# Moving the banded attention bias of two heads per group from a PE/VectorE add to a ScalarE pre-fill of the score banks

A Trainium2 kernel in raw Bass, reviewed for correctness before it was run.

## The reference

~~~python
import numpy as np
import jax
import jax.numpy as jnp
def _softmax(x, axis=-1):
    return jax.nn.softmax(x, axis=axis)
def _gelu(x):
    return jax.nn.gelu(x, approximate=True)
def _silu(x):
    return jax.nn.silu(x)
def _sigmoid(x):
    return jax.nn.sigmoid(x)
def _layernorm(x, axis=-1, eps=1e-05):
    m = jnp.mean(x, axis=axis, keepdims=True)
    v = jnp.var(x, axis=axis, keepdims=True)
    return (x - m) / jnp.sqrt(v + eps)
def _scatter_add(tgt, idx, src, axis=0):
    return tgt.at[idx].add(src)
def _segment_sum(src, seg, n):
    return jax.ops.segment_sum(src, seg, n)
kernel_name = 'mk_seq_postln_d1_jaxref_r4_0ec9a3'
def setup_inputs(seed: int=0):
    np.random.seed(seed)
    _w = jnp.asarray
    def _L0_attn_setup():
        import jax, jax.numpy as jnp
        import numpy as np
        NUM_HEADS = 32
        MAX_BIAS_LENGTH = 256
        ROPE_BASE = 10000.0
        def _rope_cos_sin(seq_len, head_dim, dtype):
            half = head_dim // 2
            inv_freq = 1.0 / ROPE_BASE ** (jnp.arange(0, half, dtype=jnp.float32) / half)
            t = jnp.arange(seq_len, dtype=jnp.float32)
            freqs = jnp.outer(t, inv_freq)
            return (jnp.cos(freqs).astype(dtype), jnp.sin(freqs).astype(dtype))
        def _apply_rope(x, cos, sin):
            half = x.shape[-1] // 2
            x1, x2 = (x[..., :half], x[..., half:])
            c = cos[None, :, None, :]
            s = sin[None, :, None, :]
            return jnp.concatenate([x1 * c - x2 * s, x1 * s + x2 * c], axis=-1)
        key = jax.random.key(seed)
        ks = jax.random.split(key, 7)
        B, S, Dm = (2, 512, 512)
        std = 1.0 / np.sqrt(Dm)
        return {'hidden_states': jax.random.normal(ks[0], (B, S, Dm), jnp.float32), 'Wq': jax.random.normal(ks[1], (Dm, Dm), jnp.float32) * std, 'Wk': jax.random.normal(ks[2], (Dm, Dm), jnp.float32) * std, 'Wv': jax.random.normal(ks[3], (Dm, Dm), jnp.float32) * std, 'Wo': jax.random.normal(ks[4], (Dm, Dm), jnp.float32) * std, 'learnable_bias': jax.random.normal(ks[5], (NUM_HEADS, MAX_BIAS_LENGTH), jnp.float32) * 0.001, 'softmax_offset': jnp.zeros((NUM_HEADS,), jnp.float32)}
    _L0_attn_in = _L0_attn_setup()
    def _L0_ffn_setup():
        import jax, jax.numpy as jnp
        import numpy as np
        BLOCK = 32
        FP4_MAX = 6.0
        FP4_EMAX = 2.0
        def _quant_dequant_mxfp4(x):
            shape = x.shape
            xb = x.reshape(*shape[:-1], shape[-1] // BLOCK, BLOCK)
            amax = jnp.max(jnp.abs(xb), axis=-1, keepdims=True)
            exp = jnp.floor(jnp.log2(jnp.maximum(amax, jnp.finfo(x.dtype).tiny))) - FP4_EMAX
            scale = jnp.where(amax > 0, jnp.exp2(exp), jnp.ones_like(amax))
            q = jnp.clip(xb / scale, -FP4_MAX, FP4_MAX)
            aq = jnp.abs(q)
            lsb = jnp.where(aq < 2.0, 0.5, jnp.where(aq < 4.0, 1.0, 2.0))
            qr = jnp.round(q / lsb) * lsb
            return (qr * scale).reshape(shape)
        key = jax.random.key(seed)
        k1, k2, k3 = jax.random.split(key, 3)
        B, S, K, N = (4, 512, 512, 512)
        inp = jax.random.normal(k1, (B, S, K), dtype=jnp.float32)
        weight = jax.random.normal(k2, (N, K), dtype=jnp.float32) * (1.0 / np.sqrt(K))
        bias = jax.random.normal(k3, (N,), dtype=jnp.float32) * 0.02
        return {'input': inp, 'weight': weight, 'bias': bias}
    _L0_ffn_in = _L0_ffn_setup()
    _d = {'L0_attn_hidden_states': _L0_attn_in['hidden_states'], 'L0_attn_Wq': _L0_attn_in['Wq'], 'L0_attn_Wk': _L0_attn_in['Wk'], 'L0_attn_Wv': _L0_attn_in['Wv'], 'L0_attn_Wo': _L0_attn_in['Wo'], 'L0_attn_learnable_bias': _L0_attn_in['learnable_bias'], 'L0_attn_softmax_offset': _L0_attn_in['softmax_offset'], 'L0_ffn_weight': _L0_ffn_in['weight'], 'L0_ffn_bias': _L0_ffn_in['bias']}
    _x0 = _d['L0_attn_hidden_states']
    _d['L0_attn_hidden_states'] = jax.random.normal(jax.random.fold_in(jax.random.key(seed), 1), (4, 1024, 512), dtype=_x0.dtype)
    del _x0
    return _d
def reference(L0_attn_hidden_states, L0_attn_Wq, L0_attn_Wk, L0_attn_Wv, L0_attn_Wo, L0_attn_learnable_bias, L0_attn_softmax_offset, L0_ffn_weight, L0_ffn_bias):
    def _L0_attn_ref(hidden_states, Wq, Wk, Wv, Wo, learnable_bias, softmax_offset):
        import jax, jax.numpy as jnp
        import numpy as np
        NUM_HEADS = 32
        MAX_BIAS_LENGTH = 256
        ROPE_BASE = 10000.0
        def _rope_cos_sin(seq_len, head_dim, dtype):
            half = head_dim // 2
            inv_freq = 1.0 / ROPE_BASE ** (jnp.arange(0, half, dtype=jnp.float32) / half)
            t = jnp.arange(seq_len, dtype=jnp.float32)
            freqs = jnp.outer(t, inv_freq)
            return (jnp.cos(freqs).astype(dtype), jnp.sin(freqs).astype(dtype))
        def _apply_rope(x, cos, sin):
            half = x.shape[-1] // 2
            x1, x2 = (x[..., :half], x[..., half:])
            c = cos[None, :, None, :]
            s = sin[None, :, None, :]
            return jnp.concatenate([x1 * c - x2 * s, x1 * s + x2 * c], axis=-1)
        B, S, Dm = hidden_states.shape
        H = NUM_HEADS
        D = Dm // H
        scale = D ** (-0.5)
        q = (hidden_states @ Wq.T).reshape(B, S, H, D)
        k = (hidden_states @ Wk.T).reshape(B, S, H, D)
        v = (hidden_states @ Wv.T).reshape(B, S, H, D)
        cos, sin = _rope_cos_sin(S, D, q.dtype)
        q = _apply_rope(q, cos, sin)
        k = _apply_rope(k, cos, sin)
        q = q.transpose(0, 2, 1, 3)
        k = k.transpose(0, 2, 1, 3)
        v = v.transpose(0, 2, 1, 3)
        scores = jnp.einsum('bhid,bhjd->bhij', q, k) * scale
        i = jnp.arange(S)[:, None]
        j = jnp.arange(S)[None, :]
        diag = i - j
        causal = diag >= 0
        in_band = causal & (diag < MAX_BIAS_LENGTH)
        bias = jnp.where(in_band, learnable_bias[:, jnp.clip(diag, 0, MAX_BIAS_LENGTH - 1)], 0.0)
        scores = scores + bias[None]
        scores = jnp.where(causal[None, None], scores, -jnp.inf)
        off = softmax_offset[None, :, None]
        m = jnp.maximum(jnp.max(scores, axis=-1), off)
        p = jnp.exp(scores - m[..., None])
        denom = jnp.sum(p, axis=-1) + jnp.exp(off - m)
        out = jnp.einsum('bhij,bhjd->bhid', p, v) / denom[..., None]
        out = out.transpose(0, 2, 1, 3).reshape(B, S, Dm)
        return out @ Wo.T
    def _L0_ffn_ref(input, weight, bias):
        import jax, jax.numpy as jnp
        import numpy as np
        BLOCK = 32
        FP4_MAX = 6.0
        FP4_EMAX = 2.0
        def _quant_dequant_mxfp4(x):
            shape = x.shape
            xb = x.reshape(*shape[:-1], shape[-1] // BLOCK, BLOCK)
            amax = jnp.max(jnp.abs(xb), axis=-1, keepdims=True)
            exp = jnp.floor(jnp.log2(jnp.maximum(amax, jnp.finfo(x.dtype).tiny))) - FP4_EMAX
            scale = jnp.where(amax > 0, jnp.exp2(exp), jnp.ones_like(amax))
            q = jnp.clip(xb / scale, -FP4_MAX, FP4_MAX)
            aq = jnp.abs(q)
            lsb = jnp.where(aq < 2.0, 0.5, jnp.where(aq < 4.0, 1.0, 2.0))
            qr = jnp.round(q / lsb) * lsb
            return (qr * scale).reshape(shape)
        orig_shape = input.shape
        a = _quant_dequant_mxfp4(input.reshape(-1, orig_shape[-1]))
        w = _quant_dequant_mxfp4(weight)
        out = jnp.einsum('mk,nk->mn', a, w) + bias
        return out.reshape(*orig_shape[:-1], weight.shape[0])
    x = L0_attn_hidden_states
    x = _layernorm(x + _L0_attn_ref(x, L0_attn_Wq, L0_attn_Wk, L0_attn_Wv, L0_attn_Wo, L0_attn_learnable_bias, L0_attn_softmax_offset), axis=-1)
    x = _layernorm(x + _L0_ffn_ref(x, L0_ffn_weight, L0_ffn_bias), axis=-1)
    return x
_drawn_inputs = setup_inputs
def setup_inputs(seed=0):
    import zlib
    import numpy as np
    out = dict(_drawn_inputs(seed))
    spreads = {'L0_attn_softmax_offset': (0.0, 2.0)}
    factors = {'L0_attn_learnable_bias': 175.54, 'L0_ffn_bias': 4.037}
    for name, (base, spread) in spreads.items():
        noise = np.random.default_rng([zlib.crc32(name.encode()), seed]).standard_normal(out[name].shape)
        drawn = base * np.exp(spread * noise) if base else spread * noise
        out[name] = jnp.asarray(drawn.astype(out[name].dtype))
    for name, factor in factors.items():
        out[name] = (out[name] * factor).astype(out[name].dtype)
    return out
~~~

## The kernel before

This version passed the check below.

Parts that the change does not touch are left out, as marked.

~~~python
from contextlib import ExitStack
import numpy as np
import concourse.bass as bass
from concourse import mybir
FP32 = mybir.dt.float32
FP32R = mybir.dt.float32r
BF16 = mybir.dt.bfloat16
I32 = mybir.dt.int32
ALU = mybir.AluOpType
ACT = mybir.ActivationFunctionType
AX = mybir.AxisListType
P = 128
B, S, DM = 4, 1024, 512
H, D = 32, 16
HALF = D // 2
BIAS = 256
HG = 4
G = H // HG
TOK = B * S
NK = DM // P
CH = 512
NCH = S // CH
NB = S // P
BAND = 3 * P
EXT = 512
PARTS = 3
STACK = 6 * D
ROWS = STACK + PARTS
VW = 2 * D
NEG = -1.0e30
LOWEST = -3.0e38
EPS = 1.0e-5
QBLK = 32
TINY = 2.0 ** -124
Q_PART = (0, 0, 0, 1, 1, 2)
K_DMAS = ((0, 3), (3, 2), (5, 1))
TILES = [(c, J) for c in range(NCH) for J in range(4 * (c + 1))]
NT = len(TILES)
NU = 2 * NT
T_OF_CHUNK = (4, NT)
def tile_cols(T):
    c, J = TILES[T]
    i0 = max(P * J, CH * c)
    return c, J, i0, CH * (c + 1) - i0
def band_cols(T):
    c, J, i0, w = tile_cols(T)
    b0 = i0 - P * J
    return b0, max(0, min(BAND - b0, w))
BANDED = [T for T in range(NT) if band_cols(T)[1]]
NBAND = len(BANDED)
# ... lines 51 to 60 left out
MAX_UNITS = max_units()
NMU = len(MAX_UNITS)
NM = HG * NMU
AHEAD = 2
SPREAD = 22
# ... lines 66 to 68 left out
PV_LEFT, EVAC_LEFT, OT_LEFT = 1, 1, 4
EVAC_0, OT_0, MT_LEFT = 9, 13, 1
RING = 3
FIRST_STEPS = AHEAD * (NM + 1)
# ... lines 73 to 90 left out
RING_ORDER = (ring_order(False), ring_order(True))
PER_GROUP = len(RING_ORDER[0])
assert PER_GROUP % RING == 0
ALL_USES = FIRST_STEPS + (G - 1) * PER_GROUP + len(RING_ORDER[1])
# ... lines 95 to 106 left out
FIRST = 8
# ... lines 108 to 111 left out
LEAD = 4
# ... lines 113 to 126 left out
def build(nc, hT, h, wqT, wkT, wvT, woT, bias, bias_rev, offset, wff, bff, cos, sin, out):
    ctx = ExitStack()
    with ctx:
        def sb(name, shape, dt=FP32):
            return ctx.enter_context(nc.sbuf_tensor(name, shape, dt))
        def sem(name):
            return ctx.enter_context(nc.semaphore(name))
        def dram(name, shape, dt):
            return nc.dram_tensor(name, shape, dt).ap()
        q_parts = dram("q_parts", [PARTS, D, H, TOK], BF16)
        k_parts = dram("k_parts", [PARTS, D, H, TOK], BF16)
        v_dram = dram("v_dram", [TOK, H * VW], FP32)
        ext_q_dram = dram("ext_q_dram", [H, EXT], FP32)
        ext_k_dram = dram("ext_k_dram", [H, EXT], FP32)
        attn = sb("attn", [P, TOK // P, DM])
        q_stack = sb("q_stack", [P, 4, HG, S], BF16)
        k_stack = sb("k_stack", [P, 4, HG, S], BF16)
        probs = sb("probs", [P, 3, HG, CH])
        v_sb = sb("v_sb", [P, 2, NB, HG * VW])
        bias_q = sb("bias_q", [P, HG, BAND])
        bias_k = sb("bias_k", [P, 2, BAND])
        bias_r = sb("bias_r", [P, 2, 2, HG - 1, BAND], FP32R)
        o_sb = sb("o_sb", [P, 2, CH])
        junk = sb("junk", [P, RING, BAND], BF16)
        work = sb("work", [P, 4, CH])
        ident = sb("ident", [P, P])
        ident16 = sb("ident16", [P, P], BF16)
        ident_r = sb("ident_r", [P, P], FP32R)
        off = sb("off", [P, H])
        neg_off = sb("neg_off", [P, H])
        mx = sb("mx", [P, 2, HG, NB, 3])
        neg_max = sb("neg_max", [P, HG * NB])
        shift = sb("shift", [P, HG * NB])
        off_shift = sb("off_shift", [P, 2, HG * NB])
# ... lines 161 to 166 left out
        ext_q = work[0:H, 1, :]
        bias_in = work[:, :, :].rearrange("p a t -> p (a t)")[:, 0:HG * BAND].rearrange("p (h c) -> p h c", h=HG)
        w_sb = attn[:, 0:12, :].rearrange("p (w k) n -> p w k n", w=3)
        hT_sb = attn[:, 12:20, :].rearrange("p (c k) t -> p c k t", c=2)
# ... lines 171 to 181 left out
        ps = ctx.enter_context(nc.psum_tensor("ps", [P, 8, CH], FP32))
# ... lines 183 to 211 left out
        NQ = DM // QBLK
        amax = sb("amax", [P, 4 * NQ])
        scale4 = sb("scale4", [P, 4 * NQ])
        pow2 = sb("pow2", [P, 4 * NQ])
        qscale = sb("qscale", [P, 4 * NQ])
        qinv = sb("qinv", [P, 4 * NQ])
        stats = sb("stats", [P, 2, W3, 6])
        mv = sb("mv", [P, 2, 2, W3, 2])
        std = sb("std", [P, 2, 2, W3])
        rstd = sb("rstd", [P, 2, 2, W3])
        nmr = sb("nmr", [P, 2, 2, W3])
        eps = sb("eps", [P, 1])
        ps_y = ps[:, 2:4, :]
        ps_a = ps[:, 4, :].bitcast(BF16).rearrange("p (w n) -> p w n", w=W3)
        ps_z = ps[:, 6:8, :]
        ps_w = ps[:, 5, :].bitcast(BF16)
        ps_at = ps[:, 0:2, :]
        sp_passed = sem("sp_passed")
        dve_passed = sem("dve_passed")
        ident_set = sem("ident_set")
        ident_ready = sem("ident_ready")
        ones_set = sem("ones_set")
        off_loaded = sem("off_loaded")
        neg_off_ready = sem("neg_off_ready")
        ext_zeroed = sem("ext_zeroed")
        ext_loaded = sem("ext_loaded")
        ext_stored = sem("ext_stored")
        w_loaded = [sem(f"w_loaded{i}") for i in range(3)]
        rope_loaded = sem("rope_loaded")
        hT_loaded = [sem(f"hT_loaded{i}") for i in range(2)]
        proj_done = sem("proj_done")
        raw_ready = sem("raw_ready")
        raw_read_dve = sem("raw_read_dve")
        sin_ready = sem("sin_ready")
        rot_ready = sem("rot_ready")
        rot_hi = sem("rot_hi")
        rest_ready = sem("rest_ready")
        rot_mid = sem("rot_mid")
        rot_lo = sem("rot_lo")
        parts_stored = [sem(f"parts_stored{i}") for i in range(4)]
        v_ready = sem("v_ready")
        v_stored = [sem(f"v_stored{i}") for i in range(2)]
        stack_loaded = [sem(f"stack_loaded{i}") for i in range(4)]
        shift_loaded = [sem(f"shift_loaded{i}") for i in range(4)]
        v_loaded = [sem(f"v_loaded{i}") for i in range(2)]
        bias_q_loaded = [sem(f"bias_q_loaded{i}") for i in range(HG)]
        bias_in_loaded = sem("bias_in_loaded")
        bias_split = sem("bias_split")
        last_head_scored = sem("last_head_scored")
        biased = sem("biased")
        ring_filled = sem("ring_filled")
        ring_read = sem("ring_read")
        shift_steps = sem("shift_steps")
        off_shift_ready = sem("off_shift_ready")
        e_off_ready = sem("e_off_ready")
        shift_split = sem("shift_split")
        scored = sem("scored")
        exp_done = sem("exp_done")
        pv_done = sem("pv_done")
        o_copied = sem("o_copied")
        den_steps = sem("den_steps")
        wo_loaded = sem("wo_loaded")
# ... lines 274 to 309 left out
        def _(sp):
# ... lines 311 to 346 left out
            def skewed(vectors, head, heads):
                return bass.AP(tensor=vectors.tensor, offset=head * EXT,
                               ap=[[1, P], [EXT, heads], [1, BAND]])
            def load_bias_q(g, hl):
                sp.dma_start(bias_q[:, hl:hl + 1, :], skewed(ext_q_dram, g * HG + hl, 1))\
                    .then_inc(bias_q_loaded[hl], 16)
            def load_bias_k(g):
                sp.dma_start(bias_in, skewed(ext_k_dram, g * HG, HG)).then_inc(bias_in_loaded, 16)
            def load_shift(n, buf):
                wait_then_address(shift_split, n + 1)
# ... lines 357 to 401 left out
            def phase2(g, last):
                for b in range(B):
                    n = g * B + b
                    more = not (last and b >= B - AHEAD)
                    wait_then_address(scored, FIRST + n * NU)
                    if not (last and b >= 1):
                        gs, bs = ahead(g, b, 3)
                        load_stack(gs, bs, bs)
                    if b == 1 and not last:
                        wait_then_address(bias_split, 3 * (g + 1))
                        load_bias_k(g + 1)
                    if not (last and b == B - 1):
                        wait_then_address(pv_done, FIRST + n * NT)
                        gv, bv = ahead(g, b, 1)
                        load_v(gv, bv, bv % 2)
                    if b == 1 and not last:
                        for hl in range(HG):
                            wait_then_address(ring_read, Use(g, b, (hl + 1) * NMU - 1, last).before + 1)
                            load_bias_q(g + 1, hl)
                    if more:
                        load_shift(n + 2, (b + 2) % B)
            loop_and_peel(sp, G, phase2)
            sp.wait_ge(scored, FIRST + 30 * NU)
            sp.dma_start(wo_sb, woT.rearrange("(k p) n -> p k n", p=P)).then_inc(wo_loaded, 16)
            sp.dma_start(wff_sb, wff.rearrange("(k p) n -> p k n", p=P)).then_inc(wff_loaded, 16)
            sp.wait_ge(ring_read, ALL_USES)
            sp.dma_start(bff_sb, bff.partition_broadcast(P)).then_inc(bff_loaded, 16)
            def load_h(t):
                sp.dma_start(h_in[t.par],
                             h[bass.ds(t.s * W3 * P, W3 * P), :].rearrange("(w p) n -> p w n", p=P))\
                    .then_inc(h_loaded[t.par], 16)
            sp.wait_ge(scored, FIRST + 31 * NU)
            load_h(Step3(0, 0))
            load_h(Step3(0, 1))
# ... lines 436 to 448 left out
        def _(pe):
            start_counters(pe, [scored, pv_done])
            def wait_bank(b, k):
                done = k // 24 * 8 + k % 24 // 3 + 1
                pe.wait_ge(v_ready if k % 3 == 2 else raw_ready, FIRST + b * 8 + done)
            def phase1(b, last):
                for c in range(NCH):
                    pe.wait_ge(hT_loaded[c], (b + 1) * 16)
                    for i in range(12):
# ... lines 458 to 462 left out
                        for kt in range(NK):
# ... lines 464 to 470 left out
                            mm = pe.matmul(ps[:, bank, :], lhsT, rhs, start=(kt == 0), stop=(kt == NK - 1))
                        mm.then_inc(proj_done, 1)
            loop_and_peel(pe, B, phase1)
            pe.wait_ge(raw_ready, FIRST + 32)
# ... lines 475 to 477 left out
            def wait_use(use):
                if not isinstance(use.before, int) or use.before >= RING:
                    pe.wait_ge(ring_read, use.before - RING + 1)
            def maxima(g, b, ks, use_of):
                for k in ks:
                    I, c0, c1 = MAX_UNITS[k % NMU]
                    hl = k // NMU
                    if k == 0:
                        pe.wait_ge(stack_loaded[b], 16 * 9 * (g + 1))
                    use = use_of(k)
                    wait_use(use)
                    pe.matmul(ps_ring[:, use.bank, 0:c1 - c0], q_stack[0:STACK, b, hl, I * P:(I + 1) * P],
                              k_stack[0:STACK, b, hl, c0:c1], start=True, stop=True).then_inc(ring_filled, 1)
            def scores(g, b, n, u, between):
                c, J, i0, w = tile_cols(u // 2)
                if u == 0:
                    pe.wait_ge(shift_loaded[b], 16 * PARTS * (g + 1))
                    pe.wait_ge(bias_split, 3 * (g + 1))
                pe.wait_ge(exp_done, slot_free(n * NU + u, 2))
                b0, bw = band_cols(u // 2)
                for hh in ((1, 0) if u % 2 else (0, 1)):
                    hl = 2 * (u % 2) + hh
                    on_pe = bw and hl < HG - 1
                    mm = pe.matmul(ps_s[:, u % 2, hh, 0:w], k_stack[0:ROWS, b, hl, J * P:(J + 1) * P],
                                   q_stack[0:ROWS, b, hl, i0:i0 + w], start=True, stop=not on_pe)
                    if on_pe:
                        for s in range(2):
                            rhs = bias_r[:, bass.ds(g % 2, 1), s, hl, b0:b0 + bw].rearrange("p a c -> p (a c)")
                            mm = pe.matmul(ps_s[:, u % 2, hh, 0:bw], ident_r[:, :], rhs,
                                           start=False, stop=(s == 1))
                    if hl == HG - 1:
                        mm.then_inc(last_head_scored, 1)
                    if hh == u % 2:
                        between()
                mm.then_inc(scored, 1)
            def pv(g, b, n, T):
                c, J, i0, w = tile_cols(T)
                pe.wait_ge(exp_done, FIRST + n * NU + 2 * T + 2)
                if T == 0:
                    pe.wait_ge(v_loaded[b % 2], 16 * (g * 2 + b // 2 + 1))
                if J == 0:
                    pe.wait_ge(o_copied, FIRST + n * 2 + c)
                for hl in range(HG):
                    mm = pe.matmul(ps_o[VW * hl:VW * (hl + 1), i0 - CH * c:CH],
                                   v_sb[:, b % 2, J, VW * hl:VW * (hl + 1)], probs[:, T % 3, hl, 0:w],
                                   start=(J == 0), stop=(T + 1 in T_OF_CHUNK))
                mm.then_inc(pv_done, 1)
            def transpose_out(g, b, n, c, last):
                pe.wait_ge(o_copied, FIRST + n * 2 + c + 1)
                use = Use(g, b, f"O{c}", last)
                wait_use(use)
                for i in range(4):
                    mm = pe.transpose(ps_ring[:, use.bank, i * P:(i + 1) * P],
                                      o_sb[:, c, i * P:(i + 1) * P], ident[:, :])
                mm.then_inc(ring_filled, 1)
            def transpose_shift(n, use):
                pe.wait_ge(shift_steps, 4 * n + 2)
# ... lines 535 to 566 left out
            loop_and_peel(pe, G, phase2)
            pe.wait_ge(exp_done, FIRST + 32 * NU)
            pe.wait_ge(ring_read, ALL_USES)
            pe.wait_ge(wo_loaded, 16)
            def transpose_weight():
                pe.wait_ge(wq_steps, 24)
                for kt in range(NK):
                    if kt:
                        pe.wait_ge(wq_copied, kt)
                    for nt in range(NK):
                        mm = pe.transpose(ps_w[:, nt * P:(nt + 1) * P], wq_nat[:, nt, kt * P:(kt + 1) * P],
                                          ident16[:, :])
                    mm.then_inc(wq_t, 1)
                pe.wait_ge(wq_copied, NK)
            def transpose_attn(s, par):
                pe.wait_ge(at_copied, s + 1)
                pe.wait_ge(at_evac, FIRST + s)
                for w in range(W3):
                    for kt in range(NK):
                        mm = pe.transpose(ps_at[:, w, kt * P:(kt + 1) * P],
                                          at_in[par][:, w, kt * P:(kt + 1) * P], ident[:, :])
                mm.then_inc(at_t, 1)
            def out_projection(s, par):
                pe.wait_ge(at_evac, FIRST + s + 1)
                pe.wait_ge(y_read, FIRST + s)
                for w in range(W3):
                    for kt in range(NK):
                        mm = pe.matmul(ps_y[:, w, :], at_T[par][:, w, kt * P:(kt + 1) * P], wo_sb[:, kt, :],
                                       start=(kt == 0), stop=(kt == NK - 1))
                mm.then_inc(y_done, 1)
            def transpose_quantised(s, par):
                pe.wait_ge(a_ready, FIRST + s + 1)
                pe.wait_ge(a_evac, FIRST + s)
                for w in range(W3):
                    for kt in range(NK):
                        mm = pe.transpose(ps_a[:, w, kt * P:(kt + 1) * P], aq[par][:, w, kt * P:(kt + 1) * P],
                                          ident16[:, :])
                mm.then_inc(a_t, 1)
            def linear(s, par):
                pe.wait_ge(a_evac, FIRST + s + 1)
                pe.wait_ge(z_read, FIRST + s)
                for w in range(W3):
                    for kt in range(NK):
                        mm = pe.matmul(ps_z[:, w, :], aq_T[par][:, w, kt * P:(kt + 1) * P], wq_T[:, kt, :],
                                       start=(kt == 0), stop=(kt == NK - 1))
                mm.then_inc(z_done, 1)
            def iteration(at):
                for work, t in ((transpose_attn, at(4)), (out_projection, at(4)),
# ... lines 615 to 619 left out
        def _(act):
            start_counters(act, [raw_ready, v_ready, exp_done, o_copied, at_evac, a_evac, out_ready])
            def phase1(b, last):
                def take_up(pair):
# ... lines 624 to 629 left out
                    if k % 8 < 7:
                        act.activation(raw[:, q % 2, :, :], ps[:, k % 8:k % 8 + 2, :], ACT.Copy,
                                       scale=scale).then_inc(raw_ready, 1)
                    else:
                        act.activation(raw[:, q % 2, 0, :], ps[:, 7, :], ACT.Copy, scale=scale)
                        act.activation(raw[:, q % 2, 1, :], ps[:, 0, :], ACT.Copy,
                                       scale=scale).then_inc(raw_ready, 1)
                    act.wait_ge(proj_done, b * 24 + k + 3)
                    act.wait_ge(v_stored[q % 2], FIRST + b * 4 * 16 + (pair // 2) * 16)
                    act.activation(v_out[:, q % 2, :, 0:D],
                                   ps[:, (k + 2) % 8, :].rearrange("p (h d) -> p h d", d=D), ACT.Copy)\
                        .then_inc(v_ready, 1)
                def split(pair):
                    c, q = pair // 4, pair % 4
                    act.wait_ge(rot_ready, FIRST + b * 8 * 2 + 2 * pair + 2)
                    act.wait_ge(parts_stored[q], FIRST + b * 2 * 96 + c * 96)
                    act.activation(part_bufs[q][:, 0, :, :], rot[:, q % 2, :, :], ACT.Copy).then_inc(rot_hi, 1)
                    act.wait_ge(rest_ready, b * 8 + pair + 1)
                    act.activation(part_bufs[q][:, 1, :, :], rest, ACT.Copy).then_inc(rot_mid, 1)
                for pair in range(8):
                    take_up(pair)
                    split(pair)
            act.wait_ge(ones_set, 3)
            loop_and_peel(act, B, phase1)
            act.wait_ge(rot_lo, 32)
            def exp_unit(g, b, n, u):
                c, J, i0, w = tile_cols(u // 2)
                if u % 2 and u // 2 in BANDED:
                    act.wait_ge(biased, n * NBAND + BANDED.index(u // 2) + 1)
                act.wait_ge(scored, FIRST + n * NU + u + 1)
                act.wait_ge(pv_done, slot_free(n * NT + u // 2, 3))
                pr = u % 2
                act.activation(probs[:, (u // 2) % 3, 2 * pr:2 * pr + 2, 0:w], ps_s[:, pr, :, 0:w],
                               ACT.Exp).then_inc(exp_done, 1)
            def copy_out(n, c, done):
                act.wait_ge(pv_done, FIRST + n * NT + done)
                act.activation(o_sb[:, c, :], ps_o, ACT.Copy).then_inc(o_copied, 1)
            def exp_off(n, b):
                act.wait_ge(off_shift_ready, n + 1)
                act.activation(e_off[:, b, :], off_shift[:, b % 2, :], ACT.Exp).then_inc(e_off_ready, 1)
            for n in range(AHEAD):
                exp_off(n, n)
            def phase2(g, last):
                for b in range(B):
                    n = g * B + b
                    for u in range(NU):
                        exp_unit(g, b, n, u)
                        if b and u == EVAC_LEFT:
                            copy_out(n - 1, 1, NT)
                        if u == EVAC_0:
                            copy_out(n, 0, T_OF_CHUNK[0])
                    if not (last and b >= B - AHEAD):
                        exp_off(n + 2, (b + 2) % B)
                    if b == B - 1:
                        copy_out(n, 1, NT)
            loop_and_peel(act, G, phase2)
            def copy_weight_T():
                for kt in range(NK):
                    act.wait_ge(wq_t, kt + 1)
                    act.activation(wq_T[:, kt, :], ps_w[:, 0:DM], ACT.Copy).then_inc(wq_copied, 1)
            def copy_attn(s, par):
                if not isinstance(s, int) or s > 1:
                    act.wait_ge(at_t, s - 1)
                act.activation(at_in[par], attn[:, bass.ds(s * W3, W3), :], ACT.Copy).then_inc(at_copied, 1)
            def copy_attn_T(s, par):
                act.wait_ge(at_t, s + 1)
                act.activation(at_T[par], ps_at, ACT.Copy).then_inc(at_evac, 1)
            def copy_quantised_T(s, par):
                act.wait_ge(a_t, s + 1)
                act.activation(aq_T[par], ps_a, ACT.Copy).then_inc(a_evac, 1)
            def root(which, s, par, stats_done, done):
                act.wait_ge(stats_done, s * 6 + 4)
# ... lines 702 to 731 left out
            act.wait_ge(ring_read, ALL_USES)
            act.wait_ge(scored, FIRST + 32 * NU)
            act.wait_ge(pv_done, FIRST + 32 * NT)
            copy_attn(0, 0)
            iterations3(act, iteration, copy_weight_T)
        @block.gpsimd
        def _(pool):
# ... lines 739 to 744 left out
            pool.wait_ge(ident_set, 1)
            pool.affine_select(out=ident[:, :], in_=ident[:, :], compare_op=ALU.not_equal, fill=1.0,
                               base=0, pattern=[[-1, P]], channel_multiplier=1).then_inc(ident_ready, 1)
            pool.wait_ge(ident_ready, 1)
            pool.tensor_copy(ident16[:, :], ident[:, :]).then_inc(ident_ready, 1)
            pool.wait_ge(ident_ready, 2)
            pool.memset(k_stack[STACK:ROWS, 0:2, :, :], 1.0).then_inc(ones_set, 1)
            pool.wait_ge(ones_set, 1)
            for r in range(2):
                pool.memset(v_out[:, r, :, D:VW], 1.0).then_inc(ones_set, 1)
            pool.memset(mx[:, :, :, :, :], LOWEST).then_inc(ident_ready, 1)
            pool.memset(eps[:, :], EPS).then_inc(ident_ready, 1)
            pool.tensor_copy(ident_r[:, :], ident[:, :]).then_inc(ident_ready, 1)
            pool.wait_ge(rope_loaded, 32)
            def phase1(b, last):
                for c in range(NCH):
                    for q in range(4):
                        pair = 4 * c + q
                        pool.wait_ge(raw_ready, FIRST + b * 8 + pair + 1)
                        pool.wait_ge(rot_ready, FIRST + b * 16 + 2 * (pair - 1))
                        pool.tensor_tensor(by_sin[:, q % 2, :, :], raw[:, q % 2, :, :],
                                           rope_cs[:, 1, q % 2, c:c + 1, :].broadcast_to([P, 2, CH]),
                                           ALU.mult).then_inc(sin_ready, 1)
            loop_and_peel(pool, B, phase1)
            pool.wait_ge(sin_ready, FIRST + 32)
            def take_bias(g, par):
                pool.wait_ge(bias_in_loaded, 16 * (g + 1))
                slot = bass.ds(par, 1)
                hi = bias_r[:, slot, 0, :, :].rearrange("p a h c -> p (a h) c")
                lo = bias_r[:, slot, 1, :, :].rearrange("p a h c -> p (a h) c")
                pool.tensor_copy(hi, bias_in[:, 0:HG - 1, ::-1]).then_inc(bias_split, 1)
                pool.wait_ge(bias_split, 3 * g + 1)
                pool.tensor_tensor(lo, bias_in[:, 0:HG - 1, ::-1], hi.bitcast(FP32), ALU.subtract)\
                    .then_inc(bias_split, 1)
                pool.tensor_copy(bias_k[:, slot, :], bias_in[:, HG - 1:HG, ::-1]).then_inc(bias_split, 1)
            take_bias(0, 0)
            pool.wait_ge(bias_split, 3)
            pool.wait_ge(rot_lo, 32)
            for i in range(4):
                pool.wait_ge(parts_stored[i], FIRST + 16 * 6 * 8)
            pool.memset(k_stack[STACK:ROWS, 2:4, :, :], 1.0).then_inc(ones_set, 1)
            pool.wait_ge(ones_set, 4)
            with pool.Fori(0, G - 1) as g:
                take_bias(g + 1, (g + 1) % 2)
            pool.wait_ge(ring_read, ALL_USES)
            pool.wait_ge(scored, FIRST + 32 * NU)
            pool.wait_ge(pv_done, FIRST + 32 * NT)
            def scale_q(s, par):
                pool.wait_ge(x2_ready, 2 * (s + 1))
                pool.wait_ge(q_steps, s * 5 + 5)
                pool.tensor_tensor(qs[par].rearrange("p w (q e) -> p (w q) e", e=QBLK),
                                   x2[par].rearrange("p w (q e) -> p (w q) e", e=QBLK),
                                   qinv[:, par * 2 * NQ:(par + 1) * 2 * NQ].unsqueeze(2)
                                   .broadcast_to([P, 2 * NQ, QBLK]), ALU.mult).then_inc(q_scaled, 1)
                pool.tensor_tensor(x2b[par], x2[par], bff_sb.unsqueeze(1).broadcast_to([P, W3, DM]),
                                   ALU.add).then_inc(x2b_ready, 1)
            def unscale_q(s, par):
                pool.wait_ge(round_steps, s * 5 + 5)
                pool.tensor_tensor(aq[par].rearrange("p w (q e) -> p (w q) e", e=QBLK),
                                   rounded.rearrange("p w (q e) -> p (w q) e", e=QBLK),
                                   qscale[:, par * 2 * NQ:(par + 1) * 2 * NQ].unsqueeze(2)
                                   .broadcast_to([P, 2 * NQ, QBLK]), ALU.mult).then_inc(a_ready, 1)
            pool.wait_ge(bff_loaded, 16)
            def iteration(at):
# ... lines 809 to 816 left out
        def _(dve):
            start_counters(dve, [raw_read_dve, rot_ready, y_read, z_read])
            dve.wait_ge(rope_loaded, 32)
            def third_part(b, pair):
                dve.wait_ge(rot_mid, b * 8 + pair + 1)
                dve.tensor_tensor(part_bufs[pair % 4][:, 2, :, :], rest, part_bufs[pair % 4][:, 1, :, :],
                                  ALU.subtract).then_inc(rot_lo, 1)
                dve.wait_ge(rot_lo, b * 8 + pair + 1)
            def phase1(b, last):
                for c in range(NCH):
                    for q in range(4):
# ... lines 828 to 834 left out
                        dve.tensor_tensor(rot[:, q % 2, 0, :], by_cos[:, 0, :], by_sin[:, q % 2, 1, :],
                                          ALU.subtract).then_inc(rot_ready, 1)
                        dve.tensor_tensor(rot[:, q % 2, 1, :], by_cos[:, 1, :], by_sin[:, q % 2, 0, :],
                                          ALU.add).then_inc(rot_ready, 1)
                        if pair:
                            third_part(b, pair - 1)
                        dve.wait_ge(rot_ready, FIRST + b * 16 + 2 * pair + 2)
                        dve.wait_ge(rot_hi, b * 8 + pair + 1)
                        dve.tensor_tensor(rest, rot[:, q % 2, :, :], part_bufs[q][:, 0, :, :],
                                          ALU.subtract).then_inc(rest_ready, 1)
                third_part(b, 7)
            loop_and_peel(dve, B, phase1)
# ... lines 847 to 853 left out
            def max_unit(g, k, par, use):
                I, c0, c1 = MAX_UNITS[k % NMU]
                hl = k // NMU
                band0 = max(P * (I + 1) - BAND, 0)
                far = min(c1, band0) - c0
                slot = 1 if c0 == 0 else 2
                dve.wait_ge(ring_filled, use.before + 1)
                if k % NMU == 0:
                    dve.wait_ge(bias_q_loaded[hl], 16 * (g + 1))
                ins = None
                if far > 0:
                    ins = dve.tensor_reduce(mx[:, par, hl, I, slot:slot + 1], ps_ring[:, use.bank, 0:far],
                                            AX.X, ALU.max)
                if c1 > band0:
                    lo = max(c0, band0)
                    t0 = BAND - (c1 - lo)
                    if far <= 0:
                        dve.sem_inc(dve_passed, 1)
                    ins = dve.tensor_tensor_reduce(
                        out=junk[:, use.bank, 0:c1 - lo], in0=ps_ring[:, use.bank, lo - c0:c1 - c0],
                        in1=bias_q[:, hl, BAND - t0 - 1::-1], scale=1.0, scalar=LOWEST, op0=ALU.add, op1=ALU.max,
                        accum_out=mx[:, par, hl, I, 0:1])
                ins.then_inc(ring_read, 1)
            def add_bias(g, n, T):
                b0, bw = band_cols(T)
                if T == 0:
                    dve.wait_ge(bias_split, 3 * (g + 1))
                dve.wait_ge(last_head_scored, n * NT + T + 1)
                tile = ps_s[:, 1, 1:2, 0:bw]
                dve.tensor_tensor(tile, tile, bias_k[:, bass.ds(g % 2, 1), b0:b0 + bw],
                                  ALU.add).then_inc(biased, 1)
            def shifts(g, n, par, last_max):
                dve.wait_ge(ring_read, last_max.before + 1)
                dve.tensor_reduce(neg_max[:, :], mx[:, par].rearrange("p h i s -> p (h i) s"),
                                  AX.X, ALU.max, negate=True).then_inc(shift_steps, 1)
                dve.wait_ge(shift_steps, 4 * n + 1)
                def by_head(t):
                    return t.rearrange("p (h i) -> p h i", h=HG)
                def heads(t):
                    return t[:, bass.ds(g * HG, HG)].unsqueeze(2).broadcast_to([P, HG, NB])
                dve.tensor_tensor(by_head(shift[:, :]), by_head(neg_max[:, :]), heads(neg_off),
                                  ALU.min).then_inc(shift_steps, 1)
                dve.wait_ge(shift_steps, 4 * n + 2)
                dve.tensor_tensor(by_head(off_shift[:, par, :]), by_head(shift[:, :]), heads(off),
                                  ALU.add).then_inc(off_shift_ready, 1)
            def split_shifts(n, use):
                dve.wait_ge(ring_filled, use.before + 1)
                src = ps_ring[0:HG * NB, use.bank, 0:P]
                dve.tensor_copy(shift_parts[:, 0, :], src).then_inc(shift_steps, 1)
                dve.wait_ge(shift_steps, 4 * n + 3)
                dve.tensor_tensor(shift_rest[:, :], src, shift_parts[:, 0, :], ALU.subtract).then_inc(ring_read, 1)
                dve.wait_ge(ring_read, use.before + 1)
                dve.tensor_copy(shift_parts[:, 1, :], shift_rest[:, :]).then_inc(shift_steps, 1)
                dve.wait_ge(shift_steps, 4 * n + 4)
                dve.tensor_tensor(shift_parts[:, 2, :], shift_rest[:, :], shift_parts[:, 1, :],
                                  ALU.subtract).then_inc(shift_split, 1)
            def normalise(g, b, n, c, last):
                use = Use(g, b, f"O{c}", last)
# ... lines 912 to 915 left out
                dve.tensor_tensor(den[:, c], o[:, :, :, D],
                                  e_off[:, b, :].rearrange("p (h i) -> p i h", h=HG)[:, c * 4:(c + 1) * 4, :],
                                  ALU.add).then_inc(den_steps, 1)
                dve.wait_ge(den_steps, f * 2 + 1)
                dve.reciprocal(rden[:, c], den[:, c]).then_inc(den_steps, 1)
                dve.wait_ge(den_steps, f * 2 + 2)
                dst = attn[:, b * NB + c * 4:b * NB + c * 4 + 4, bass.ds(g * HG * D, HG * D)]
                dve.tensor_tensor(dst.rearrange("p i (h d) -> p i h d", h=HG), o[:, :, :, 0:D],
                                  rden[:, c].unsqueeze(3).broadcast_to([P, 4, HG, D]),
                                  ALU.mult).then_inc(ring_read, 1)
            for n in range(AHEAD):
# ... lines 927 to 932 left out
            def phase2(g, last):
                def next_shifts(g, b, n):
                    g1, b1 = ahead(g, b, 1)
                    dve.wait_ge(shift_loaded[b1], 16 * PARTS * (g1 + 1))
                    split_shifts(n + 2, Use(g, b, "M", last))
                for b in range(B):
                    n = g * B + b
                    ga, ba = ahead(g, b)
                    more = not (last and b >= B - AHEAD)
                    def use_of(what):
                        return Use(g, b, what, last)
                    for u in range(NU):
                        inner, behind = units_beside(u) if more else ((), ())
                        if u % 2 and u // 2 in BANDED:
                            add_bias(g, n, u // 2)
                        for ks in (inner, behind):
                            for k in ks:
                                max_unit(ga, k, ba % 2, use_of(k))
                        if b and u == MT_LEFT and not (last and b > B - AHEAD):
                            next_shifts(g, b - 1, n - 1)
                        if more and u == SPREAD - 1:
                            shifts(ga, n + 2, ba % 2, use_of(NM - 1))
                        if b and u == OT_LEFT:
                            normalise(g, b - 1, n - 1, 1, last)
                        if u == OT_0:
                            normalise(g, b, n, 0, last)
                    if more and b == B - 1:
                        next_shifts(g, b, n)
                    if b == B - 1:
                        normalise(g, b, n, 1, last)
            loop_and_peel(dve, G, phase2)
            MASK = 0x7F800000
            ROUND = 1.5 * 2.0 ** 22
# ... lines 966 to 1001 left out
            dve.wait_ge(wff_loaded, 16)
            dve.wait_ge(scored, FIRST + 32 * NU)
            dve.wait_ge(pv_done, FIRST + 32 * NT)
            for i in range(2):
                x = wff_sb[:, 2 * i:2 * i + 2, :]
# ... lines 1007 to 1032 left out
            def residual1(t):
                dve.wait_ge(y_done, t.s + 1)
                dve.wait_ge(h_loaded[t.par], 16 * (t.turn + 1))
                dve.tensor_tensor(yv[t.par], ps_y, h_in[t.par], ALU.add).then_inc(y_read, 1)
            def residual2(t):
                dve.wait_ge(z_done, t.s + 1)
                dve.wait_ge(x2b_ready, t.s + 1)
                dve.wait_ge(out_ready, FIRST + 2 * t.s)
                dve.tensor_tensor(zv, ps_z, x2b[t.par], ALU.add).then_inc(z_read, 1)
            def iteration(at):
                ln, rd = at(3), at(1)
# ... lines 1044 to 1092 left out
def kernel(**inputs):
# ... lines 1094 to 1109 left out
    args = {k: nc.dram_tensor(k, list(v.shape), FP32, kind="ExternalInput").ap() for k, v in arrays.items()}
    out = nc.dram_tensor("out", [TOK, DM], FP32, kind="ExternalOutput").ap()
# ... lines 1112 to 1115 left out
~~~

## The change

Heads 2 and 3 of each group no longer get their banded bias from PE identity matmuls (head 2) or a VectorE add in PSUM (head 3). ScalarE writes the bias, and zeros past the band, into the two odd score banks as soon as it has taken the previous exponentials out of them. The score matmuls then accumulate onto that content with `start=False`. This removes the `add_bias` step from VectorE and two matmuls per banded tile from PE, and it keeps the bias in full fp32.

~~~diff
--- before.py
+++ after.py
@@ -143,10 +143,10 @@
         k_stack = sb("k_stack", [P, 4, HG, S], BF16)
         probs = sb("probs", [P, 3, HG, CH])
         v_sb = sb("v_sb", [P, 2, NB, HG * VW])
         bias_q = sb("bias_q", [P, HG, BAND])
-        bias_k = sb("bias_k", [P, 2, BAND])
-        bias_r = sb("bias_r", [P, 2, 2, HG - 1, BAND], FP32R)
+        bias_s = sb("bias_s", [P, 2, 2, BAND])
+        bias_r = sb("bias_r", [P, 2, 2, 2, BAND], FP32R)
         o_sb = sb("o_sb", [P, 2, CH])
         junk = sb("junk", [P, RING, BAND], BF16)
         work = sb("work", [P, 4, CH])
         ident = sb("ident", [P, P])
@@ -220,8 +220,9 @@
         std = sb("std", [P, 2, 2, W3])
         rstd = sb("rstd", [P, 2, 2, W3])
         nmr = sb("nmr", [P, 2, 2, W3])
         eps = sb("eps", [P, 1])
+        zero = sb("zero", [P, 2])
         ps_y = ps[:, 2:4, :]
         ps_a = ps[:, 4, :].bitcast(BF16).rearrange("p (w n) -> p w n", w=W3)
         ps_z = ps[:, 6:8, :]
         ps_w = ps[:, 5, :].bitcast(BF16)
@@ -230,8 +231,9 @@
         dve_passed = sem("dve_passed")
         ident_set = sem("ident_set")
         ident_ready = sem("ident_ready")
         ones_set = sem("ones_set")
+        zero_set = sem("zero_set")
         off_loaded = sem("off_loaded")
         neg_off_ready = sem("neg_off_ready")
         ext_zeroed = sem("ext_zeroed")
         ext_loaded = sem("ext_loaded")
@@ -256,10 +258,9 @@
         v_loaded = [sem(f"v_loaded{i}") for i in range(2)]
         bias_q_loaded = [sem(f"bias_q_loaded{i}") for i in range(HG)]
         bias_in_loaded = sem("bias_in_loaded")
         bias_split = sem("bias_split")
-        last_head_scored = sem("last_head_scored")
-        biased = sem("biased")
+        seeded = sem("seeded")
         ring_filled = sem("ring_filled")
         ring_read = sem("ring_read")
         shift_steps = sem("shift_steps")
         off_shift_ready = sem("off_shift_ready")
@@ -494,21 +495,22 @@
                     pe.wait_ge(shift_loaded[b], 16 * PARTS * (g + 1))
                     pe.wait_ge(bias_split, 3 * (g + 1))
                 pe.wait_ge(exp_done, slot_free(n * NU + u, 2))
                 b0, bw = band_cols(u // 2)
-                for hh in ((1, 0) if u % 2 else (0, 1)):
+                in_bank = bw and u % 2
+                if in_bank:
+                    pe.wait_ge(seeded, n * NBAND + BANDED.index(u // 2) + 1)
+                for hh in range(2):
                     hl = 2 * (u % 2) + hh
-                    on_pe = bw and hl < HG - 1
                     mm = pe.matmul(ps_s[:, u % 2, hh, 0:w], k_stack[0:ROWS, b, hl, J * P:(J + 1) * P],
-                                   q_stack[0:ROWS, b, hl, i0:i0 + w], start=True, stop=not on_pe)
-                    if on_pe:
+                                   q_stack[0:ROWS, b, hl, i0:i0 + w], start=not in_bank,
+                                   stop=bool(in_bank or not bw), skip_group_check=bool(in_bank))
+                    if bw and not in_bank:
                         for s in range(2):
                             rhs = bias_r[:, bass.ds(g % 2, 1), s, hl, b0:b0 + bw].rearrange("p a c -> p (a c)")
                             mm = pe.matmul(ps_s[:, u % 2, hh, 0:bw], ident_r[:, :], rhs,
                                            start=False, stop=(s == 1))
-                    if hl == HG - 1:
-                        mm.then_inc(last_head_scored, 1)
-                    if hh == u % 2:
+                    if hh == 0:
                         between()
                 mm.then_inc(scored, 1)
             def pv(g, b, n, T):
                 c, J, i0, w = tile_cols(T)
@@ -653,28 +655,45 @@
             loop_and_peel(act, B, phase1)
             act.wait_ge(rot_lo, 32)
             def exp_unit(g, b, n, u):
                 c, J, i0, w = tile_cols(u // 2)
-                if u % 2 and u // 2 in BANDED:
-                    act.wait_ge(biased, n * NBAND + BANDED.index(u // 2) + 1)
                 act.wait_ge(scored, FIRST + n * NU + u + 1)
                 act.wait_ge(pv_done, slot_free(n * NT + u // 2, 3))
                 pr = u % 2
                 act.activation(probs[:, (u // 2) % 3, 2 * pr:2 * pr + 2, 0:w], ps_s[:, pr, :, 0:w],
                                ACT.Exp).then_inc(exp_done, 1)
+            def seed(g, T):
+                c, J, i0, w = tile_cols(T)
+                b0, bw = band_cols(T)
+                if T == 0:
+                    act.wait_ge(bias_split, 3 * (g + 1))
+                if w > bw:
+                    act.activation(ps_s[:, 1, :, bw:w], zero[:, :].unsqueeze(2).broadcast_to([P, 2, w - bw]),
+                                   ACT.Copy)
+                act.activation(ps_s[:, 1:2, :, 0:bw], bias_s[:, bass.ds(g % 2, 1), :, b0:b0 + bw], ACT.Copy)\
+                    .then_inc(seeded, 1)
+            def seed_after(g, u, more):
+                if u % 2 and u + 2 < NU:
+                    if u // 2 + 1 in BANDED:
+                        seed(g, u // 2 + 1)
+                elif u % 2 and more:
+                    seed(*more, 0)
             def copy_out(n, c, done):
                 act.wait_ge(pv_done, FIRST + n * NT + done)
                 act.activation(o_sb[:, c, :], ps_o, ACT.Copy).then_inc(o_copied, 1)
             def exp_off(n, b):
                 act.wait_ge(off_shift_ready, n + 1)
                 act.activation(e_off[:, b, :], off_shift[:, b % 2, :], ACT.Exp).then_inc(e_off_ready, 1)
             for n in range(AHEAD):
                 exp_off(n, n)
+            act.wait_ge(zero_set, 1)
+            seed(0, 0)
             def phase2(g, last):
                 for b in range(B):
                     n = g * B + b
                     for u in range(NU):
                         exp_unit(g, b, n, u)
+                        seed_after(g, u, (g,) if b < B - 1 else () if last else (g + 1,))
                         if b and u == EVAC_LEFT:
                             copy_out(n - 1, 1, NT)
                         if u == EVAC_0:
                             copy_out(n, 0, T_OF_CHUNK[0])
@@ -753,8 +772,9 @@
             for r in range(2):
                 pool.memset(v_out[:, r, :, D:VW], 1.0).then_inc(ones_set, 1)
             pool.memset(mx[:, :, :, :, :], LOWEST).then_inc(ident_ready, 1)
             pool.memset(eps[:, :], EPS).then_inc(ident_ready, 1)
+            pool.memset(zero[:, :], 0.0).then_inc(zero_set, 1)
             pool.tensor_copy(ident_r[:, :], ident[:, :]).then_inc(ident_ready, 1)
             pool.wait_ge(rope_loaded, 32)
             def phase1(b, last):
                 for c in range(NCH):
@@ -771,13 +791,14 @@
                 pool.wait_ge(bias_in_loaded, 16 * (g + 1))
                 slot = bass.ds(par, 1)
                 hi = bias_r[:, slot, 0, :, :].rearrange("p a h c -> p (a h) c")
                 lo = bias_r[:, slot, 1, :, :].rearrange("p a h c -> p (a h) c")
-                pool.tensor_copy(hi, bias_in[:, 0:HG - 1, ::-1]).then_inc(bias_split, 1)
+                pool.tensor_copy(hi, bias_in[:, 0:2, ::-1]).then_inc(bias_split, 1)
                 pool.wait_ge(bias_split, 3 * g + 1)
-                pool.tensor_tensor(lo, bias_in[:, 0:HG - 1, ::-1], hi.bitcast(FP32), ALU.subtract)\
+                pool.tensor_tensor(lo, bias_in[:, 0:2, ::-1], hi.bitcast(FP32), ALU.subtract)\
                     .then_inc(bias_split, 1)
-                pool.tensor_copy(bias_k[:, slot, :], bias_in[:, HG - 1:HG, ::-1]).then_inc(bias_split, 1)
+                pool.tensor_copy(bias_s[:, slot, :, :].rearrange("p a h c -> p (a h) c"), bias_in[:, 2:HG, ::-1])\
+                    .then_inc(bias_split, 1)
             take_bias(0, 0)
             pool.wait_ge(bias_split, 3)
             pool.wait_ge(rot_lo, 32)
             for i in range(4):
@@ -873,16 +894,8 @@
                         out=junk[:, use.bank, 0:c1 - lo], in0=ps_ring[:, use.bank, lo - c0:c1 - c0],
                         in1=bias_q[:, hl, BAND - t0 - 1::-1], scale=1.0, scalar=LOWEST, op0=ALU.add, op1=ALU.max,
                         accum_out=mx[:, par, hl, I, 0:1])
                 ins.then_inc(ring_read, 1)
-            def add_bias(g, n, T):
-                b0, bw = band_cols(T)
-                if T == 0:
-                    dve.wait_ge(bias_split, 3 * (g + 1))
-                dve.wait_ge(last_head_scored, n * NT + T + 1)
-                tile = ps_s[:, 1, 1:2, 0:bw]
-                dve.tensor_tensor(tile, tile, bias_k[:, bass.ds(g % 2, 1), b0:b0 + bw],
-                                  ALU.add).then_inc(biased, 1)
             def shifts(g, n, par, last_max):
                 dve.wait_ge(ring_read, last_max.before + 1)
                 dve.tensor_reduce(neg_max[:, :], mx[:, par].rearrange("p h i s -> p (h i) s"),
                                   AX.X, ALU.max, negate=True).then_inc(shift_steps, 1)
@@ -942,10 +955,8 @@
                     def use_of(what):
                         return Use(g, b, what, last)
                     for u in range(NU):
                         inner, behind = units_beside(u) if more else ((), ())
-                        if u % 2 and u // 2 in BANDED:
-                            add_bias(g, n, u // 2)
                         for ks in (inner, behind):
                             for k in ks:
                                 max_unit(ga, k, ba % 2, use_of(k))
                         if b and u == MT_LEFT and not (last and b > B - AHEAD):
~~~

## The check

The check is the build for the chip, then a run in the instruction-level simulator with its race detector on. The run must end, and the outputs must be finite and agree with the reference within bounds. The ways it can end:

A. it passes
B. a data race: two accesses to the same memory (SBUF, PSUM or DRAM) that nothing orders, a PSUM bank conflict among them
C. a semaphore race: a wait that different increments can meet, or an increment or clear that is not ordered with a wait and can change what the wait sees
D. deadlock or hang: instructions wait on each other for ever, whether the build finds the cycle, the simulator stops, or the run times out
E. NaN or inf turns up in an output or on the way
F. wrong values: finite, but they differ from the reference by more than the check allows
G. a read of memory that was never written or still holds another tile's data, or an access out of bounds
H. the build refuses the kernel: no space, an operand or instruction that the hardware rules do not allow, or a check of the builder such as low-precision accumulation
I. the chip stops the program with an error

## The review, before the run

**Written-bits, the core bet.** By the Trainium skill's PSUM page, ScalarE writes do not touch the written-bits. A matmul without the start flag adds only where a bit is already set. Every column 0:w of both odd banks must therefore have its bit set on all partitions.
- Phase 1 writes all eight banks with `ps[:, bank, :]`, which is 512 columns. Its last group leaves every bit set.
- In phase 2, the odd banks see `start=True` only for tiles with `bw == 0`. With `b0 = i0 - P*J` these are c=1, J=0 (b0=512) and c=1, J=1 (b0=384), so T=4 and T=5. Both have w=512 and 128 output partitions, so each clears the bank and sets all of it again.
- The ring and `pv` use other banks. The bits stay set.

**Coverage of the seed.** T=0 and T=8 have bw=384 and w=512. T=6 has 128 of 512, and T=7 has 256 of 512. Each gets zeros over `bw:w`. The other banded tiles have bw == w. No matmul accumulates onto old scores.

**Counts of `seeded`.** BANDED is 0–3 and 6–11, so NBAND=10.
- ScalarE seeds T=0 once before the loop, then T=1,2,3,6..11, then T=0 of the next batch. This matches `n * NBAND + BANDED.index(u // 2) + 1`.
- After u=7 and u=9 the next tile is unbanded and nothing is seeded. After u=11 comes T=6. The last batch passes `()` and leaves no stray seed.

**Seed to matmul.** PE waits on `seeded`. The zero fill carries no increment, but it precedes the incrementing write on the same engine. The two-part `raw` copy before `raw_ready` already relies on the same order.

**Previous contents.** The seed for T+1 follows `exp_unit` of the same banks, which waited on `scored`, so PE has finished there. PE cannot return before `seeded`. For an unbanded tile it waits on `exp_done`.

**First seed.** It follows `act.wait_ge(rot_lo, 32)`, so phase 1's reads of those banks have ended. `zero_set` covers the zero tile.

**Bias slots.**
- `bias_s` has two slots by g%2. Pool refills slot (g+1)%2 only after `bias_in_loaded`. SP issues that load after `scored` reaches FIRST+(4g+1)*NU.
- PE could only reach that count after every seed of group g-1, so its reads are over.
- The early seed for g+1 waits for `bias_split` 3*(g+2). That load is issued at b=1 of group g and needs nothing ScalarE does later, so there is no cycle.

**Orders lost with `add_bias`.** `shifts` overwrites `off_shift[:, par]`, which `exp_off` read two batches earlier. VectorE still waits on `ring_filled` from PE work placed after `exp_done` waits of this batch, so the order survives.

**Shapes and space.** Seed input and output are both [P,1,2,bw], in fp32 on both sides. Bias buffers shrink from 21504 to 18432 bytes per partition. `bias_in[:, 0:2]` and `bias_in[:, 2:HG]` cover all four heads. `between()` still runs after the first head. `skip_group_check` is set only on the start-less matmuls.

**Numerics.** The causal fill of -1e30 plus a score stays finite, and exp gives 0. The bias of head 2 is now exact fp32 instead of a hi/lo split.

**Least trusted place.** `exp_unit` reads `ps_s[:, 1]`, and the seed overwrites it on the same engine with no wait on `exp_done`. Elsewhere the kernel orders even same-engine reuse with semaphores: `third_part` waits on its own `rot_lo` before `rest` is rewritten, and `junk` has one buffer per ring slot. ScalarE is strict FIFO, and the hazard the VectorE page of the Trainium skill measures is read-after-write. A write after an earlier read on an in-order engine should be safe, but a strict race detector could still report it.

A 0.64, B 0.18, C 0.02, D 0.02, E 0.02, F 0.06, G 0.01, H 0.04, I 0.01.

Forecast: A

## The result

The version failed with a data race.

~~~text
RaceCondition: Single-core race (core 0)
WRITE(ps) without proper synchronization with prior op READ(ps) which is Activation instruction #138, but this WRITE is only synchronized with Activation instructions through #136.
Prior Instruction I-5204 : ACT Activation wait:S[pv_done]>=R[Activation_tmp_5196] out=[dt.float32@probs_set+1024:[[6144, 128], [1, 1024]]] in=[dt.float32@ps_set+2560:[[4096, 128], [1, 1024]], 0, 1, 0] func=ActivationFunctionType.Exp  update:S[exp_done]++1
Current Instruction I-5213 : ACT Activation out=[dt.float32@ps_set+2560:[[4096, 128], [512, 2], [1, 384]]] in=[dt.float32@bias_s_set:R[Activation_tmp_5211][[1536, 128], [1, 768]], 0, 1, 0] func=ActivationFunctionType.Copy  update:S[seeded]++1
~~~

## The repair

A later version passed the same check. Against the failing version:

~~~diff
--- before.py
+++ after.py
@@ -655,50 +655,51 @@
             loop_and_peel(act, B, phase1)
             act.wait_ge(rot_lo, 32)
             def exp_unit(g, b, n, u):
                 c, J, i0, w = tile_cols(u // 2)
                 act.wait_ge(scored, FIRST + n * NU + u + 1)
                 act.wait_ge(pv_done, slot_free(n * NT + u // 2, 3))
                 pr = u % 2
                 act.activation(probs[:, (u // 2) % 3, 2 * pr:2 * pr + 2, 0:w], ps_s[:, pr, :, 0:w],
                                ACT.Exp).then_inc(exp_done, 1)
-            def seed(g, T):
+            def seed(g, T, done=0):
                 c, J, i0, w = tile_cols(T)
                 b0, bw = band_cols(T)
                 if T == 0:
                     act.wait_ge(bias_split, 3 * (g + 1))
+                act.wait_ge(exp_done, FIRST + done)
                 if w > bw:
                     act.activation(ps_s[:, 1, :, bw:w], zero[:, :].unsqueeze(2).broadcast_to([P, 2, w - bw]),
                                    ACT.Copy)
                 act.activation(ps_s[:, 1:2, :, 0:bw], bias_s[:, bass.ds(g % 2, 1), :, b0:b0 + bw], ACT.Copy)\
                     .then_inc(seeded, 1)
-            def seed_after(g, u, more):
+            def seed_after(g, n, u, more):
                 if u % 2 and u + 2 < NU:
                     if u // 2 + 1 in BANDED:
-                        seed(g, u // 2 + 1)
+                        seed(g, u // 2 + 1, n * NU + u + 1)
                 elif u % 2 and more:
-                    seed(*more, 0)
+                    seed(*more, 0, n * NU + u + 1)
             def copy_out(n, c, done):
                 act.wait_ge(pv_done, FIRST + n * NT + done)
                 act.activation(o_sb[:, c, :], ps_o, ACT.Copy).then_inc(o_copied, 1)
             def exp_off(n, b):
                 act.wait_ge(off_shift_ready, n + 1)
                 act.activation(e_off[:, b, :], off_shift[:, b % 2, :], ACT.Exp).then_inc(e_off_ready, 1)
             for n in range(AHEAD):
                 exp_off(n, n)
             act.wait_ge(zero_set, 1)
             seed(0, 0)
             def phase2(g, last):
                 for b in range(B):
                     n = g * B + b
                     for u in range(NU):
                         exp_unit(g, b, n, u)
-                        seed_after(g, u, (g,) if b < B - 1 else () if last else (g + 1,))
+                        seed_after(g, n, u, (g,) if b < B - 1 else () if last else (g + 1,))
                         if b and u == EVAC_LEFT:
                             copy_out(n - 1, 1, NT)
                         if u == EVAC_0:
                             copy_out(n, 0, T_OF_CHUNK[0])
                     if not (last and b >= B - AHEAD):
                         exp_off(n + 2, (b + 2) % B)
                     if b == B - 1:
                         copy_out(n, 1, NT)
             loop_and_peel(act, G, phase2)
~~~

## Which parts matter

Each of these was run through the same check:

- only the part of the repair at lines 664 to 664 (from `def seed(g, T):`) of the failing version: failed with a data race, as before
- the repair without its part at lines 669 to 669 (from `if w > bw:`) of the failing version: failed with a data race, as before

## Why

**The fault.** `exp_unit` for an odd unit reads `ps_s[:, 1]` with an Exp. `seed_after` then calls `seed`, whose ScalarE Copy writes the same two banks. No wait on `exp_done` stands between the read and the write. The waits left in `seed` are none or, for T=0, `act.wait_ge(bias_split, 3 * (g + 1))`, which says nothing about the Exp.

**The message, counted out.** `ps` has 4096 columns per partition, and `ps_set+2560` is bank 5. The read `[1, 1024]` covers banks 5 and 6, which are `ps_s[:, 1]`. The write `[512, 2], [1, 384]` covers the first 384 columns of each.

- The Exp writes `probs_set+1024` with 1024 elements, so it is heads 2 and 3 of slot 0, with w=512. Of the tiles with T % 3 == 0, only T=0 and T=6 have w=512.
- The seed has bw=384. After T=0 comes T=1, with w=bw=384. After T=6 comes T=7, with bw=256. The pair is therefore unit u=1 of T=0 and the seed of T=1. Since w equals bw, there is no zero fill in it.

The instruction numbers agree with the first batch, if `k` is three times `pair`; the line that sets it is left out, but 24 projection units over 8 pairs imply it.
- Phase 1 issues 33 activations per batch: four per pair and one extra where `k % 8` is 7. Four batches give 132.
- Two `exp_off` make 134. `seed(0, 0)` issues a zero fill and a bias copy, reaching 136.
- The Exp of u=0 is #137 and the Exp of u=1 is #138. The seed follows as the next activation.

The limit of #136 also follows. ScalarE waited on `scored` for u=1. PE had waited on `seeded` before producing it, and that increment came from #136. No wait orders #138 before the write.

Every seed after the first directly follows the Exp that reads its banks, so by the code each has the same gap. The tool stopped at this one.

**The repair.** The working line is `act.wait_ge(exp_done, FIRST + done)`, placed ahead of both the zero fill and the bias copy. With `done = n * NU + u + 1` it waits for the increment of the Exp just issued. For `seed(0, 0)`, `done=0` waits for `FIRST`, which asks for no `exp_unit`; none precedes that seed.

The runs decide this. The repair without the wait failed as before. The signature `def seed(g, T, done=0):` alone also failed as before. The signature, the added `n` in `seed_after` and the two changed calls of `seed` only carry the count to the wait.

This is a real ordering edge: the write now starts after the read has completed. It is not a change that only hides the pair from the checker.

**What has nothing to do with it.** The written-bits scheme, the zero fill, `skip_group_check`, the shapes of `bias_s` and `bias_r` and the count of `seeded` are unchanged by the repair, and the repaired version passed.

**Not settled.** Whether the failing version would have given right values without the race detector is not run.

## On a chip

Nothing shown settles it. The Trainium skill's ScalarE page says that back-to-back ACTIVATEs overlap by about 93 ns, so the seed can start before the Exp has finished; but no page measures a ScalarE write overtaking an earlier ScalarE read, and the engine's queue is in order. What is certain is only that the checker objects.

## The review in hindsight

The review found the exact pair and named it the least trusted place: "the seed overwrites it on the same engine with no wait on `exp_done`". It then chose A, giving B only 0.18.

The step that went wrong is the weight given to "A write after an earlier read on an in-order engine should be safe" over the rest of that sentence, "a strict race detector could still report it". For this pair the detector did not count in-order issue as order. The review's own example argued the other way. In `third_part`, VectorE reads `rest` and then waits on its own `rot_lo` before its next instruction that rewrites `rest`, which is the same write-after-read on one engine.

The paragraph "Previous contents" also stopped short. It showed that PE was finished with the banks and did not ask whether the Exp was. In the version before, PE wrote those banks next, under `pe.wait_ge(exp_done, slot_free(n * NU + u, 2))`. For the banded tiles the change gave ScalarE that role without an equal wait.

The checks of written-bits, seed coverage, `seeded` counts and bias slots were not contradicted: the repair left them alone and passed.

## What to carry to other kernels

When a change hands the next write of a buffer to the engine that last read it, carry over the wait that guarded the old writer. This check reported a ScalarE read followed by a ScalarE write of the same banks as a race until a wait on the read's own semaphore stood between them. Look for waits an engine makes on its own semaphore elsewhere in the kernel, since they suggest which same-engine orders may need one. A completion count that has come back through another engine covers no instruction after the one whose increment it carried, here #136, so not #138.
